# A change to a kernel

A Trainium2 kernel in raw Bass. Each change is traced through the code before it is run; then its result is given, and at the end why.

## The inputs

From the reference program:

~~~python
kernel_name = 'mk_decoder_preln_d1_seqx_r4_f9e012'
~~~

The reference program's inputs, by name, type and shape:

~~~text
x: float32 [1, 2048, 256]
ctx_1024: float32 [1, 1601, 256]
mask_BxSxS2_bf1: bool [1, 2048, 1601]
L0_attn_Wq: float32 [256, 256]
L0_attn_bq: float32 [256]
L0_attn_Wv: float32 [256, 256]
L0_attn_bv: float32 [256]
L0_attn_anomaly_matrix: float32 [256, 256]
L0_xattn_Wq: float32 [256, 256]
L0_xattn_Wkv: float32 [256, 512]
L0_xattn_Wo: float32 [256, 256]
L0_ffn_W1: float32 [4, 256, 1024]
L0_ffn_b1: float32 [4, 1024]
L0_ffn_W2: float32 [4, 1024, 256]
L0_ffn_b2: float32 [4, 256]
L0_ffn_Wg: float32 [256, 4]
L0_ffn_bg: float32 [4]
~~~

## The kernel

This version passes the check below. Parts that the changes do not touch are left out, as marked.

~~~python
from contextlib import ExitStack
import numpy as np
import concourse.bass as bass
from concourse import mybir
ALU = mybir.AluOpType
ACT = mybir.ActivationFunctionType
AX = mybir.AxisListType
F32 = mybir.dt.float32
F32R = mybir.dt.float32r
F16 = mybir.dt.float16
BF16 = mybir.dt.bfloat16
U8 = mybir.dt.uint8
I32 = mybir.dt.int32
U32 = mybir.dt.uint32
P = 128
N = 2048
D = 256
C = D // P
T = N // P
M = 1601
H = 4
HD = D // H
KB = 402
MP = 4 * KB
# ... lines 25 to 27 left out
E = 4
DF = 1024
FC = DF // P
# ... lines 31 to 36 left out
REC = D + 4
BLOCKS = T + E - 1
XROWS = SPARE + E * P
V_TOP = 4096.0
XHALF = 2 * 512
# ... lines 42 to 71 left out
def build(nc, io):
    with ExitStack() as ctx:
        emit(nc, io, ctx)
def emit(nc, io, ctx):
    def sb(name, shape, dt, on=None):
        return (on or ctx).enter_context(nc.sbuf_tensor(name, shape, dt))
    def sem(name):
        return ctx.enter_context(nc.semaphore(name))
    u_dram = nc.dram_tensor("u_dram", [T, P, 2 * C, P], F32, kind="Internal").ap()
    rows_dram = nc.dram_tensor("rows_dram", [XROWS, REC], F32, kind="Internal").ap()
# ... lines 82 to 84 left out
    cross_out = ctx.enter_context(nc.psum_tensor("cross_out", [P, 512], F32))
# ... lines 86 to 96 left out
    bg_row = sb("bg_row", [P, E], F32)
    wg = sb("wg", [P, C, E], F32)
    wq_cross = sb("wq_cross", [P, 2, C, D], F32R)
# ... lines 100 to 107 stand in the diff
    w_stage = sb("w_stage", [P, 2, C * DF], F32, ffn)
    b1_row = sb("b1_row", [P, E * DF], F32, ffn)
    b2_row = sb("b2_row", [P, E * D], F32, ffn)
    rows = sb("rows", [P, RING, REC], F32, ffn)
    xn_f = sb("xn_f", [P, D], F32, ffn)
    xt_f = sb("xt_f", [P, 2, C, P], F32R, ffn)
    hidden = sb("hidden", [P, DF], F32, ffn)
    ht = sb("ht", [P, 2, FC, P], F32R, ffn)
    base_f = sb("base_f", [P, D], F32, ffn)
    out_f = sb("out_f", [P, 2, D], F32, ffn)
    who = sb("who", [P, RING, 1], U32, ffn)
# ... lines 119 to 132 stand in the diff
    vals_self = sb("vals_self", [P, T, 2, D], F32R, keep)
    keys_cross = sb("keys_cross", [P, 2, H, MP], F32R, keep)
    vals_cross = sb("vals_cross", [P, MC, H, 2, HD], F16, keep)
# ... lines 136 to 154 left out
    wk_dup = sb("wk_dup", [P, 2, C, H, 2, HD], F32R, pro2)
    wv_cross = sb("wv_cross", [P, 2, C, D], F32R, pro2)
    ctx_raw = sb("ctx_raw", [P, C, KB], F32, pro2)
    ctx_t = sb("ctx_t", [P, 2, C, MP], F32R, pro2)
    v_f32 = sb("v_f32", [P, MC, D], F32, pro2)
# ... lines 160 to 172 stand in the diff
    xn = sb("xn", [P, D], F32, loop)
# ... lines 174 to 186 stand in the diff
    bs3 = sb("bs3", [P, 6], F32, loop)
    mv3 = sb("mv3", [P, 2], F32, loop)
# ... lines 189 to 196 left out
    xden = sb("xden", [P, 2, H], F32, loop)
    xcoef = sb("xcoef", [P, 3, H], F32, loop)
    logits = sb("logits", [P, E], F32, loop)
# ... lines 200 to 210 stand in the diff
    s_ln = sem("s_ln")
    s_lnd = sem("s_lnd")
# ... lines 213 to 257 left out
    s_used = sem("s_used")
# ... lines 259 to 280 left out
    x_used = sem("x_used")
    o_summed = sem("o_summed")
    o_step = sem("o_step")
    o_ready = sem("o_ready")
    o_flipped = sem("o_flipped")
# ... lines 286 to 309 left out
    routed = sem("routed")
# ... lines 311 to 313 left out
    attention_done = sem("attention_done")
    pad_dest = sem("pad_dest")
    pad_dest_i = sem("pad_dest_i")
    pads_out = sem("pads_out")
    table_step = sem("table_step")
    table_ready = sem("table_ready")
    w_loaded = [sem("w_loaded_even"), sem("w_loaded_odd")]
    b_loaded = sem("b_loaded")
    w_hi = sem("w_hi")
    w_lo = sem("w_lo")
# ... lines 324 to 383 left out
    def _(sp):
        sp.dma_start(x_all[:, :, :], io["x"].rearrange("(t p) d -> p t d", p=P)).then_inc(s_x_in, 16)
        for n, w in enumerate(("WqT", "AT", "WvT")):
            sp.dma_start(w_raw[:, n, :, :], io[w].rearrange("(c p) n -> p c n", p=P)).then_inc(s_w0, 16)
        sp.dma_start(bq_col[:, :], io["bq"].rearrange("(c p) -> p c", p=P), allow_slow_non_contiguous=True).then_inc(s_w0, 16)
        sp.dma_start(bv_row[:, :], bass.AP(io["bv"].tensor, 0, [[0, P], [1, D]])).then_inc(s_w0, 16)
        sp.dma_start(bg_row[:, :], bass.AP(io["bg"].tensor, 0, [[0, P], [1, E]])).then_inc(s_w0, 16)
        sp.dma_start(wg[:, :, :], io["Wg"].rearrange("(c p) e -> p c e", p=P)).then_inc(s_w0, 16)
# ... lines 392 to 397 left out
        wkv = io["Wkv"].rearrange("(c p) n -> p c n", p=P)
        sp.dma_start(w2_raw[:, 0, :, :], wkv[:, :, 0:D]).then_inc(s_w2, 16)
        sp.dma_start(w2_raw[:, 1, :, :], wkv[:, :, D:2 * D]).then_inc(s_w2, 16)
        sp.dma_start(w2_raw[:, 2, :, :], io["xWq"].rearrange("(c p) n -> p c n", p=P)).then_inc(s_w2, 16)
        sp.dma_start(w2_raw[:, 3, :, :], io["Wo"].rearrange("(c p) n -> p c n", p=P)).then_inc(s_w2, 16)
        ctx_v = io["ctxT"].rearrange("(c p) m -> p c m", p=P)
# ... lines 404 to 409 left out
        def loads_a(t):
            sp.dma_start(u_tile[:, :, :].bitcast(F32), u_dram[bass.ds(t, 1), :, :, :].rearrange("a p c s -> p (a c) s")).then_inc(u_loaded, 16)
        def loads_x(t):
            sp.dma_start(x_tile[:, :], io["x"][bass.ds(t * P, P), :]).then_inc(x_loaded, 16)
        def loads_m(t):
            sp.dma_start(mask_tile[:, :], io["mask"][bass.ds(t * P, P), :]).then_inc(mask_loaded, 16)
# ... lines 416 to 418 left out
        def body(j, k):
# ... lines 420 to 422 left out
            if k < T - 1:
                sp.wait_ge(scores_ready, 4 * j + 4)
                loads_a(j + 1)
# ... lines 426 to 433 stand in the diff
                sp.wait_ge(w_hi, n - 1)
                sp.wait_ge(w_lo, n - 1)
            if n < E:
                sp.dma_start(w_stage[:, n % 2, :].rearrange("p (c n) -> p c n", c=C),
                             io["W1"][e].rearrange("(c p) n -> p c n", p=P)).then_inc(w_loaded[n % 2], 16)
# ... lines 439 to 447 stand in the diff
        def load_rows(b, k):
            if k >= 1:
                sp.wait_ge(rows_loaded, 16 * b)
            row = sp.value_load(table[0:1, 0, bass.ds(b, 1)], min_val=0, max_val=XROWS - P)
            sp.dma_start(rows[:, k % RING, :], rows_dram[bass.ds(row, P), :]).then_inc(rows_loaded, 16)
        for b in range(2):
            load_rows(b, b)
        def blocks(b, k):
            if k < BLOCKS - 2:
# ... lines 457 to 461 left out
        sp.wait_ge(f_stored, 16 * BLOCKS)
    @block.gpsimd
    def _(pool):
# ... lines 465 to 469 left out
        pool.iota(token[:, :], pattern=[[0, 1]], base=0, channel_multiplier=1,
                  allow_small_or_imprecise_dtypes=True).then_inc(s_const, 1)
        pool.iota(expert_w[:, :], pattern=[[-1, E]], base=E, channel_multiplier=0,
                  allow_small_or_imprecise_dtypes=True).then_inc(s_const, 1)
        pool.iota(seen[:, :], pattern=[[REGION, E]], base=0, channel_multiplier=0,
                  allow_small_or_imprecise_dtypes=True).then_inc(s_const, 1)
        pool.iota(region_base[:, :], pattern=[[REGION, E]], base=0, channel_multiplier=0,
# ... lines 477 to 483 stand in the diff
        pool.iota(block_no[:, 1, :], pattern=[[P, BLOCKS]], base=0, channel_multiplier=0,
                  allow_small_or_imprecise_dtypes=True).then_inc(s_const, 1)
        pool.wait_ge(s_const, 2)
        pool.affine_select(out=ident[:, :], in_=ident[:, :], compare_op=ALU.not_equal, fill=1.0, base=0,
                           pattern=[[-1, P]], channel_multiplier=1).then_inc(s_const, 1)
        pool.affine_select(out=below[:, :], in_=below[:, :], compare_op=ALU.is_gt, fill=0.0, base=0,
                           pattern=[[1, P]], channel_multiplier=-1).then_inc(s_const, 1)
# ... lines 491 to 498 left out
        pool.partition_all_reduce(v_max[:, 1:2], v_max[:, 0:1], P, bass.bass_isa.ReduceOp.max).then_inc(s_vall, 1)
        pool.wait_ge(s_pro1, 6)
        pool.memset(mask_bias[:, M:MP], PAD_BIAS).then_inc(s_pads, 1)
        pool.memset(pads[:, :], 0.0).then_inc(s_pads, 1)
        pool.wait_ge(s_pads, 2)
        pool.memset(pads[:, D:REC], NOBODY).then_inc(s_pads, 1)
        pool.memset(record[:, D + 1:REC], 0.0).then_inc(s_pads, 1)
        pool.wait_ge(s_pads, 4)
        for n in range(E):
            pool.dma_start(rows_dram[SPARE + n * P:SPARE + (n + 1) * P, :], pads[:, :]).then_inc(s_pad_ok, 16)
        def body(j, k):
            a, b, c = k < T, 1 <= k <= T, k >= 2
            if c:
                if k > 2:
                    pool.wait_ge(routed, 16 * (j - 2))
                pool.wait_ge(x1_copied, j - 1)
                pool.wait_ge(s_pads, 4)
                pool.tensor_copy(record[:, 0:D], x1_old[:, :]).then_inc(record_filled, 1)
            if b:
# ... lines 518 to 526 left out
                pool.tensor_scalar(mask_bias[:, 0:M], mask_tile[:, :], -1.0, MASKED, ALU.add, ALU.mult).then_inc(bias_ready, 1)
            if a:
# ... lines 529 to 531 left out
                pool.tensor_copy(norm_col[:, :], norms[:, bass.ds(j, 1)]).then_inc(norm_ready, 1)
                pool.wait_ge(stats1, 2 * j + 2)
                pool.tensor_tensor(rs1[:, 1:2], rs1[:, 0:1], minus_half[:, 0:1], ALU.pow).then_inc(rstd1, 1)
            if c:
# ... lines 536 to 540 left out
                pool.tensor_copy(record[:, D:D + 1], token[:, :]).then_inc(token_set, 1)
                pool.wait_ge(token_set, j - 1)
                pool.wait_ge(s_pads, 4)
                pool.tensor_scalar(token[:, :], token[:, :], float(P), 1.0, ALU.add, ALU.mult).then_inc(token_next, 1)
# ... lines 545 to 547 left out
                pool.indirect_dma_start(out=rows_dram[:, :], out_offset=bass.IndirectOffsetOnAxis(ap=dest_i[:, 0:1], axis=0),
                                        in_=record[:, :], in_offset=None).then_inc(routed, 16)
        run_pipeline(pool, body)
        for e in range(E):
            pool.wait_ge(pad_dest_i, 1)
# ... lines 553 to 580 left out
    def _(pe):
# ... lines 582 to 702 left out
        def small(use, j, k, ready, value, filled, work):
            pe.wait_ge(ready, value)
            wait_bank(use, j, k)
            work(flip[:, bank(use), :]).then_inc(filled, 1)
        def flip_row(src):
            def work(out):
                for c in range(C):
                    tr = pe.transpose(out[:, c * P:(c + 1) * P], src[:, c * P:(c + 1) * P], ident[:, :])
                return tr
            return work
# ... lines 713 to 723 left out
        def body(j, k):
# ... lines 725 to 776 left out
            if b:
                cross_scores(j, k, 1, 1)
# ... lines 779 to 785 stand in the diff
                self_values(j, k, 2)
            if b:
# ... lines 788 to 790 left out
            if c:
                small(("wo",), j, k, ot_lo, j - 1, wo_ready,
# ... lines 793 to 801 left out
            if c:
                small(("x3",), j, k, xn3_ready, j - 1, x3_flipped, flip_row(xn3))
# ... lines 804 to 809 left out
            if c:
                small(("gate",), j, k, x3t_ready, j - 1, gate_ready, gate)
# ... lines 812 to 831 left out
        def blocks(b, k):
# ... lines 833 to 841 left out
            if k < BLOCKS:
                if k == 0:
                    pe.wait_ge(w_lo, E)
                pe.wait_ge(f_xt_lo, b + 1)
                off = pe.value_load(table[0:1, 1, bass.ds(b, 1)], min_val=0, max_val=(E - 1) * DF)
                for n in range(2):
                    three(scores[:, n, :], lambda a, c: xt_f[:, a, c, :],
                          lambda p, c: w1s[:, p, c, bass.ds(off + n * 512, 512)]).then_inc(f_h, 1)
            if k < BLOCKS - 1:
                flip_x(b + 1, k + 1)
            if k >= 1:
                if k == 1:
                    pe.wait_ge(w_lo, 2 * E)
# ... lines 855 to 866 left out
    def _(act):
        def copy(out, in_, **kw):
            return act.activation(out, in_, ACT.Copy, **kw)
        act.wait_ge(s_w0, 16 * 7)
        for n in range(3):
            copy(w_self[:, n, 0, :, :], w_raw[:, n, :, :]).then_inc(s_wsplit_hi, 1)
        for g in range(GROUPS):
            for c in range(C):
# ... lines 875 to 878 left out
                copy(xt_pro[:, 0, c, :], flip[:, c, :]).then_inc(s_pthi, 1)
# ... lines 880 to 883 left out
            for n in range(4):
                act.wait_ge(s_vt, 4 * g + n + 1)
                copy(vals_self[:, 4 * g + n, 0, :], v_tmp[:, n % 2, :]).then_inc(s_vhi, 1)
            for o in range(C):
# ... lines 888 to 890 left out
                out = self_out if o == 0 else cross_out
# ... lines 892 to 894 left out
        copy(barrier[:, 0:1], ident[:, 0:1]).then_inc(s_pro1, 1)
# ... lines 896 to 898 left out
        for dup in range(2):
            copy(wk_dup[:, 0, :, :, dup, :], w2_raw[:, 0, :, :].rearrange("p c (h d) -> p c h d", h=H)).then_inc(s_w2hi, 1)
        for n, w in ((1, wv_cross), (2, wq_cross), (3, wo_cross)):
            copy(w[:, 0, :, :], w2_raw[:, n, :, :]).then_inc(s_w2hi, 1)
        for g in range(4):
            act.wait_ge(s_ctx, 16 * (g + 1))
            act.wait_ge(s_vsc, 1)
            copy(ctx_t[:, 0, :, g * KB:min((g + 1) * KB, M)], ctx_raw[:, :, 0:min(KB, M - g * KB)]).then_inc(s_ctxhi, 1)
        for g in range(4):
            for h in range(H):
                act.wait_ge(s_k, H * g + h + 1)
                copy(keys_cross[:, 0, h, g * KB:(g + 1) * KB], scores[:, h, 0:KB]).then_inc(s_khi, 1)
        for m in range(MC):
# ... lines 912 to 915 left out
            copy(v_f32[0:rows, m, :], flip[0:rows, m % 2, 0:D]).then_inc(s_vxf, 1)
        act.wait_ge(s_vsc, 4)
        for m in range(MC):
            act.activation(vals_cross[:, m, :, 0, :], v_f32[:, m, :].rearrange("p (h d) -> p h d", h=H), ACT.Copy,
                           scale=v_scale[:, 0:1]).then_inc(s_vxhi, 1)
        act.wait_ge(s_vxlo, MC)
# ... lines 922 to 927 stand in the diff
            act.wait_ge(x_flipped, 16 * t + 4 * h + g + 1)
            if h + g + k > 3 + 0:
# ... lines 930 to 932 left out
            if not (k == 1 and h == 0):
                act.wait_ge(x_used, 16 * t + 4 * h + g - 3)
            copy(ps_cross[0:rows, g, 0, 0:w], flip[0:rows, bank(use), 0:w]).then_inc(x_hi, 1)
        def self_hi(j, k, g):
            act.wait_ge(s_flipped, 4 * j + g + 1)
            if k >= 1:
                act.wait_ge(s_used, 4 * j + g - 3)
            copy(ps_self[:, g, 0, :], flip[:, bank(("s", g)), :]).then_inc(s_hi, 1)
        def body(j, k):
# ... lines 942 to 944 left out
            if b:
                act.wait_ge(xn_flipped, j)
                copy(xt[:, 0, :, :], flip[:, bank(("xn",)), 0:D].rearrange("p (c s) -> p c s", c=C)).then_inc(xt_hi, 1)
            if c:
                cross_hi(j, k, 2, 3)
            if b:
                act.wait_ge(q_ready, j)
# ... lines 952 to 957 stand in the diff
                act.wait_ge(q_flipped, j)
                if k >= 2:
                    act.wait_ge(xs_ready, 8 * (j - 1))
                act.activation(qt[:, :, :], flip[:, bank(("qs",)), :].rearrange("p (h s) -> p h s", h=H), ACT.Copy,
                               scale=HD ** -0.5).then_inc(qt_ready, 1)
# ... lines 963 to 975 left out
                cross_exp(j, k, 0, 0)
            if a:
# ... lines 978 to 991 stand in the diff
            if c:
                act.wait_ge(x3_flipped, j - 1)
                if k > 2:
                    act.wait_ge(gate_ready, j - 2)
                copy(x3t[:, :, :], flip[:, bank(("x3",)), 0:D].rearrange("p (c s) -> p c s", c=C)).then_inc(x3t_ready, 1)
            if b:
                cross_hi(j, k, 1, 1)
                cross_exp(j, k, 2, 0)
# ... lines 1000 to 1005 stand in the diff
                cross_exp(j, k, 3, 1)
        def self_exps(j, k, half):
            if half == 0:
                act.wait_ge(self_max, j + 1)
                if k >= 1:
                    act.wait_ge(s_used, 4 * j)
                    act.wait_ge(x1_ready, j)
            banks = slice(half * NB // 2, (half + 1) * NB // 2)
            act.activation(exp_self[:, half * N // 2:(half + 1) * N // 2].rearrange("p (n s) -> p n s", n=NB // 2),
                           scores[:, banks, :], ACT.Exp, bias=sneg[:, 0:1],
                           accum_out=sden[:, half:half + 1]).then_inc(self_exp, 1)
        def cross_exp(j, k, h, half):
# ... lines 1018 to 1020 left out
                    act.wait_ge(o_step, 3 * (j - 1))
            cols = slice(XHALF, MP) if half else slice(0, XHALF)
# ... lines 1023 to 1039 stand in the diff
                copy(xt_f[:, 0, :, :], self_out[:, 0:D].rearrange("p (c s) -> p c s", c=C)).then_inc(f_xt_hi, 1)
            def gelu(b, n):
                act.wait_ge(f_bias, 2 * b + n + 1)
                cols = slice(n * 512, (n + 1) * 512)
                act.activation(hidden[:, cols], hidden[:, cols], ACT.Gelu).then_inc(f_gelu, 1)
            if k == 0:
                x_hi_f(0)
            if k >= 1:
                for n in range(2):
# ... lines 1049 to 1051 left out
                    copy(ht[:, 0, 4 * n:4 * n + 4, :], flip[:, n, :].rearrange("p (c s) -> p c s", c=4)).then_inc(f_ht_hi, 1)
            if k < BLOCKS:
                gelu(b, 0)
            if k < BLOCKS - 1:
                x_hi_f(b + 1)
            if k < BLOCKS:
# ... lines 1058 to 1060 left out
    def _(dve):
        def low(out, full, hi):
            return dve.tensor_tensor(out, full, hi, ALU.subtract)
# ... lines 1064 to 1070 left out
        dve.tensor_scalar(lnw[:, 0, :], mv_pro[:, :, 1], EPS, None, ALU.add).then_inc(s_lnd, 1)
        for n in range(3):
            dve.wait_ge(s_wsplit_hi, n + 1)
            low(w_self[:, n, 1, :, :], w_raw[:, n, :, :], w_self[:, n, 0, :, :].bitcast(F32)).then_inc(s_wsplit_lo, 1)
        dve.wait_ge(s_ln, 2)
        dve.scalar_tensor_tensor(out=norms[:, :], in0=lnw[:, 1, :], scalar=float(D) ** 0.5, in1=lnw[:, 2, :],
                                 op0=ALU.mult, op1=ALU.mult).then_inc(s_lnd, 1)
        dve.wait_ge(s_lnd, 2)
        dve.tensor_scalar(lnw[:, 3, :], norms[:, :], 1e-9, None, ALU.add).then_inc(s_lnd, 1)
# ... lines 1080 to 1082 left out
        dve.tensor_tensor(lnw[:, 5, :], lnw[:, 4, :], lnw[:, 1, :], ALU.mult).then_inc(s_lnd, 1)
        dve.wait_ge(s_lnd, 5)
        for t in range(T):
            dve.tensor_scalar(x_all[:, t, :], x_all[:, t, :], mv_pro[:, t, 0:1], lnw[:, 5, t:t + 1],
                              ALU.subtract, ALU.mult).then_inc(s_xs, 1)
        for g in range(GROUPS):
            for c in range(C):
                dve.wait_ge(s_pthi, C * g + c + 1)
                low(xt_pro[:, 1, c, :], flip[:, c, :], xt_pro[:, 0, c, :].bitcast(F32)).then_inc(s_ptlo, 1)
            for o in range(C):
                dve.wait_ge(s_qhi, C * g + o + 1)
                cols = slice(g * 512, (g + 1) * 512)
# ... lines 1095 to 1097 left out
            for n in range(4):
# ... lines 1099 to 1102 left out
                dve.tensor_tensor(v_tmp[:, n % 2, :], scores[:, 2 + n // 2, (n % 2) * D:(n % 2 + 1) * D], bv_row[:, :],
                                  ALU.add).then_inc(s_vt, 1)
# ... lines 1105 to 1122 left out
        for dup in range(2):
            dve.wait_ge(s_w2hi, dup + 1)
            for c in range(C):
                op = low(wk_dup[:, 1, c, :, dup, :], w2_raw[:, 0, c, :].rearrange("p (h d) -> p h d", h=H),
# ... lines 1127 to 1129 left out
        for n, w in ((1, wv_cross), (2, wq_cross), (3, wo_cross)):
            dve.wait_ge(s_w2hi, 2 + n)
            low(w[:, 1, :, :], w2_raw[:, n, :, :], w[:, 0, :, :].bitcast(F32)).then_inc(s_w2lo, 1)
        for g in range(4):
            dve.wait_ge(s_ctxhi, g + 1)
            cols = slice(g * KB, min((g + 1) * KB, M))
            low(ctx_t[:, 1, :, cols], ctx_raw[:, :, 0:min(KB, M - g * KB)], ctx_t[:, 0, :, cols].bitcast(F32)).then_inc(s_ctxlo, 1)
        for g in range(4):
            for h in range(H):
                dve.wait_ge(s_khi, H * g + h + 1)
                cols = slice(g * KB, (g + 1) * KB)
                low(keys_cross[:, 1, h, cols], scores[:, h, 0:KB], keys_cross[:, 0, h, cols].bitcast(F32)).then_inc(s_klo, 1)
        dve.wait_ge(s_vxf, MC)
        dve.tensor_reduce(v_max[:, 0:1], v_f32[:, :, :], AX.XY, ALU.max, apply_absolute_value=True).then_inc(s_vmax, 1)
        dve.wait_ge(s_vall, 2)
        dve.tensor_scalar(v_max[:, 2:3], v_max[:, 1:2], 1e-30, 1.0 / V_TOP, ALU.max, ALU.mult).then_inc(s_vsc, 1)
# ... lines 1146 to 1148 left out
        for m in range(MC):
            dve.wait_ge(s_vxhi, m + 1)
            dve.wait_ge(s_vsc, 4)
            dve.scalar_tensor_tensor(out=vals_cross[:, m, :, 1, :], in0=v_f32[:, m, :].rearrange("p (h d) -> p h d", h=H),
                                     scalar=v_scale[:, 0:1], in1=vals_cross[:, m, :, 0, :], op0=ALU.mult,
                                     op1=ALU.subtract).then_inc(s_vxlo, 1)
# ... lines 1155 to 1160 stand in the diff
            w = len(XG[g]) * P
            rows = P if g < NG - 1 else MLAST
            dve.wait_ge(x_hi, 16 * t + 4 * h + g + 1)
            low(ps_cross[0:rows, g, 1, 0:w], flip[0:rows, bank(use), 0:w], ps_cross[0:rows, g, 0, 0:w]).then_inc(x_lo, 1)
        def self_lo(j, k, g):
            dve.wait_ge(s_hi, 4 * j + g + 1)
            low(ps_self[:, g, 1, :], flip[:, bank(("s", g)), :], ps_self[:, g, 0, :].bitcast(F32)).then_inc(s_lo, 1)
        def part_max(j, k, n):
            dve.wait_ge(scores_ready, 4 * j + n + 1)
            dve.tensor_reduce(smax[:, n:n + 1], scores[:, n, :], AX.X, ALU.max).then_inc(max_part, 1)
        def cross_max(j, k, h, half):
# ... lines 1172 to 1179 left out
            cols = slice(2 * half * KB, 2 * (half + 1) * KB)
            dve.tensor_tensor_reduce(exp_cross[:, h % 2, cols].rearrange("p (n s) -> p n s", n=2),
                                     scores[:, 2 * half:2 * half + 2, 0:KB],
                                     mask_bias[:, cols].rearrange("p (n s) -> p n s", n=2), -1.0,
                                     xneg[:, h % 2, 0:1] if half else MAX_CAP, ALU.add, ALU.min,
                                     xneg[:, h % 2, half:half + 1]).then_inc(xmax if half else xmax_a, 1)
        def body(j, k):
# ... lines 1187 to 1189 left out
            if b:
                dve.wait_ge(xt_hi, j)
                low(xt[:, 1, :, :], flip[:, bank(("xn",)), 0:D].rearrange("p (c s) -> p c s", c=C),
# ... lines 1193 to 1197 left out
            if b:
                dve.wait_ge(qs_hi, j)
                low(qs[:, :, 1, :], flip[:, bank(("xq",)), 0:D].rearrange("p (h d) -> p h d", h=H),
# ... lines 1201 to 1206 stand in the diff
                part_max(j, k, 2)
            if c:
                cross_lo(j, k, 3, 1)
                cross_lo(j, k, 3, 2)
            if a:
                part_max(j, k, 3)
                dve.wait_ge(max_part, 4 * j + 4)
                dve.tensor_reduce(sneg[:, 0:1], smax[:, :], AX.X, ALU.max, negate=True).then_inc(self_max, 1)
# ... lines 1215 to 1219 left out
                cross_max(j, k, 0, 0)
            if a:
# ... lines 1222 to 1227 stand in the diff
                dve.wait_ge(o_step, 3 * (j - 1) - 2)
                dve.reciprocal(xcoef[:, 0, :], xcoef[:, 2, :]).then_inc(o_step, 1)
# ... lines 1230 to 1241 stand in the diff
                cross_max(j, k, 1, 0)
            if a:
# ... lines 1244 to 1246 left out
            if a:
                dve.wait_ge(self_exp, 2 * j + 2)
                dve.tensor_tensor(ssum[:, :], sden[:, 0:1], sden[:, 1:2], ALU.add).then_inc(sum_ready, 1)
# ... lines 1250 to 1253 left out
                dve.tensor_tensor(scoef[:, 1:2], scoef[:, 0:1], norm_col[:, :], ALU.mult).then_inc(coef_step, 1)
            if c:
                dve.wait_ge(ot_hi, j - 1)
                low(ot[:, 1, :, :], flip[:, bank(("o",)), 0:D].rearrange("p (c s) -> p c s", c=C),
                    ot[:, 0, :, :].bitcast(F32)).then_inc(ot_lo, 1)
# ... lines 1259 to 1264 stand in the diff
                dve.wait_ge(x_loaded, 16 * (j + 1))
                if k >= 1:
                    dve.wait_ge(x1_copied, j)
                dve.scalar_tensor_tensor(out=x1[:, :], in0=self_out[:, 0:D], scalar=scoef[:, 1:2], in1=x_tile[:, :],
                                         op0=ALU.mult, op1=ALU.add).then_inc(x1_ready, 1)
                dve.wait_ge(x1_ready, j + 1)
                dve.bn_stats(bs1[:, :], x1[:, :]).then_inc(stats1, 1)
            if c:
                dve.wait_ge(wo_ready, j - 1)
                dve.wait_ge(record_filled, j - 1)
                dve.tensor_tensor(record[:, 0:D], flip[:, bank(("wo",)), 0:D], record[:, 0:D], ALU.add).then_inc(x2_ready, 1)
                dve.wait_ge(x2_ready, j - 1)
                dve.bn_stats(bs3[:, :], record[:, 0:D]).then_inc(stats3, 1)
            if a:
# ... lines 1279 to 1281 left out
                dve.tensor_scalar(rs1[:, 0:1], mv1[:, 1:2], EPS, None, ALU.add).then_inc(stats1, 1)
            if b:
                cross_lo(j, k, 0, 2)
            if c:
                dve.wait_ge(stats3, 2 * (j - 1) - 1)
# ... lines 1287 to 1292 stand in the diff
                dve.wait_ge(rstd3, j - 1)
                dve.tensor_scalar(xn3[:, :], record[:, 0:D], mv3[:, 0:1], rs3[:, 1:2], ALU.subtract,
                                  ALU.mult).then_inc(xn3_ready, 1)
# ... lines 1296 to 1298 left out
            if a:
                dve.wait_ge(rstd1, j + 1)
                dve.tensor_scalar(xn[:, :], x1[:, :], mv1[:, 0:1], rs1[:, 1:2], ALU.subtract, ALU.mult).then_inc(xn_ready, 1)
# ... lines 1302 to 1310 left out
            if c:
                gates(j, k, 2)
# ... lines 1313 to 1318 stand in the diff
                cross_max(j, k, 3, 1)
                cross_lo(j, k, 2, 1)
            if c:
                destination(j, k)
        def gates(j, k, part):
            def after(n):
                dve.wait_ge(gate_step, 6 * (j - 2) + n)
            if part == 0:
                dve.wait_ge(gate_ready, j - 1)
                dve.tensor_tensor(logits[:, :], flip[:, bank(("gate",)), 0:E], bg_row[:, :], ALU.add).then_inc(logits_ready, 1)
                dve.wait_ge(logits_ready, j - 1)
                dve.tensor_reduce(gsc[:, 0, 0:1], logits[:, :], AX.X, ALU.max).then_inc(gate_step, 1)
            elif part == 1:
                after(1)
                dve.scalar_tensor_tensor(out=gsc[:, 1, :], in0=logits[:, :], scalar=gsc[:, 0, 0:1], in1=expert_w[:, :],
                                         op0=ALU.is_equal, op1=ALU.mult).then_inc(gate_step, 1)
                after(2)
                dve.tensor_reduce(gsc[:, 2, 0:1], gsc[:, 1, :], AX.X, ALU.max).then_inc(gate_step, 1)
            else:
                after(3)
                dve.tensor_scalar(gsc[:, 3, 0:1], gsc[:, 2, 0:1], 0.0, float(E), ALU.is_equal, ALU.mult).then_inc(gate_step, 1)
                after(4)
                dve.tensor_tensor(gsc[:, 4, 0:1], gsc[:, 3, 0:1], gsc[:, 2, 0:1], ALU.add).then_inc(gate_step, 1)
# ... lines 1342 to 1347 left out
        def ranks(j, k):
            dve.wait_ge(rank_ready, j - 1)
            dve.tensor_tensor(rank_e[:, :], flip[:, bank(("rank",)), 0:E], seen[:, :], ALU.add).then_inc(rank_added, 1)
            dve.wait_ge(rank_added, j - 1)
            dve.tensor_tensor(seen[:, :], flip[:, bank(("rank",)), E:2 * E], seen[:, :], ALU.add).then_inc(rank_used, 1)
        def destination(j, k):
            dve.tensor_tensor_reduce(gsc[:, 5, :], rank_e[:, :], onehot[:, :], 1.0, 0.0, ALU.mult, ALU.add,
                                     dest[:, 0:1]).then_inc(dest_step, 1)
            dve.wait_ge(dest_step, j - 1)
            if k > 2:
                dve.wait_ge(routed, 16 * (j - 2))
            dve.tensor_copy(dest_i[:, :], dest[:, :]).then_inc(dest_ready, 1)
        run_pipeline(dve, body)
        dve.wait_ge(s_pads, 4)
        dve.wait_ge(rank_used, T)
# ... lines 1363 to 1379 stand in the diff
            step(dve.tensor_tensor(ends[:, e:e + 1], ends[:, e - 1:e], need[:, e:e + 1], ALU.add))
# ... lines 1381 to 1388 stand in the diff
                                      op0=ALU.mult, op1=ALU.add))
        dve.tensor_copy(table[:, 0, :], tab[:, 3, :]).then_inc(table_ready, 1)
        step(dve.tensor_scalar(tab[:, 4, :], tab[:, 0, :], float(E - 1), float(DF), ALU.min, ALU.mult))
        dve.tensor_copy(table[:, 1, :], tab[:, 4, :]).then_inc(table_ready, 1)
        dve.wait_ge(table_ready, 2)
# ... lines 1394 to 1410 stand in the diff
            if k >= 1:
                dve.wait_ge(f_mean, b)
# ... lines 1413 to 1420 left out
            dve.tensor_scalar(rs_f[:, 0:1], mv_f[:, 1:2], EPS, None, ALU.add).then_inc(f_eps, 1)
        def normalise(b, k):
# ... lines 1423 to 1425 left out
            dve.tensor_scalar(xn_f[:, :], rows[:, k % RING, 0:D], mv_f[:, 0:1], rs_f[:, 1:2], ALU.subtract,
                              ALU.mult).then_inc(f_xn, 1)
        def blocks(b, k):
            def x_lo_f(b):
                dve.wait_ge(f_xt_hi, b + 1)
                low(xt_f[:, 1, :, :], self_out[:, 0:D].rearrange("p (c s) -> p c s", c=C),
# ... lines 1432 to 1438 left out
            if k >= 1:
                for n in range(2):
                    dve.wait_ge(f_ht_hi, 2 * (b - 1) + n + 1)
                    low(ht[:, 1, 4 * n:4 * n + 4, :], flip[:, n, :].rearrange("p (c s) -> p c s", c=4),
# ... lines 1443 to 1445 left out
            if k < BLOCKS:
                off = dve.value_load(table[0:1, 1, bass.ds(b, 1)], min_val=0, max_val=(E - 1) * DF)
                for n in range(2):
# ... lines 1449 to 1451 left out
                    dve.tensor_tensor(hidden[:, n * 512:(n + 1) * 512], scores[:, n, :],
                                      b1_row[:, bass.ds(off + n * 512, 512)], ALU.add).then_inc(f_bias, 1)
# ... lines 1454 to 1457 left out
            if k >= 1:
# ... lines 1459 to 1461 left out
                dve.tensor_tensor(base_f[:, :], rows[:, (k - 1) % RING, 0:D], b2_row[:, bass.ds(off2, D)],
                                  ALU.add).then_inc(f_base, 1)
# ... lines 1464 to 1467 left out
                dve.tensor_tensor(out_f[:, (k - 1) % 2, :], cross_out[:, 0:D], base_f[:, :], ALU.add).then_inc(f_out, 1)
        run_blocks(dve, blocks)
def kernel(**inputs):
# ... lines 1471 to 1496 left out
    arrays, io = {}, {}
    for name, a in laid_out.items():
        arrays[name] = _np.ascontiguousarray(a)
        io[name] = nc.dram_tensor(name, arrays[name].shape, _mybir.dt.from_np(arrays[name].dtype), kind="ExternalInput").ap()
    io["out"] = nc.dram_tensor("out", (N, D), F32, kind="ExternalOutput").ap()
# ... lines 1502 to 1504 left out
~~~

## The check

Each version is built for the chip and then run in the instruction-level simulator with its race detector on. The run must end, and the outputs must be finite and agree with the reference within bounds. A version can fail by a data race, a semaphore race, a deadlock, NaN or inf, wrong values, a read of memory that it has not written, or a refusal by the build. The simulator fills memory that was never written with NaN and refuses most reads of bytes that still belong to an earlier tile. The race detector takes semaphore waits and drains, with what follows from them, as order. Queue order serves between TensorE's matmuls and transposes, except in the row-tile case below; on another engine it does not order a compute instruction's write after an earlier compute instruction's read, whatever the distance. It also counts as data races, when nothing orders them, two engines on one PSUM bank and 32-partition quadrant, reads included; two matmuls from different row tiles of one tiling mode into one bank and quadrant; and two Pool instructions in which different Q7 cores both read or both write the same 16 partitions, the cores being counted from each operand's start partition. A wait on an engine's compute instruction covers its earlier compute instructions. Most reads of SBUF or PSUM bytes last written under another tensor's name are refused, padding included.

## Change 1, to the kernel above

~~~diff
--- before.py
+++ after.py
@@ -100,8 +100,15 @@
     wo_cross = sb("wo_cross", [P, 2, C, D], F32R)
     region_base = sb("region_base", [P, E], F32)
     lane = sb("lane", [P, 1], F32)
-    sixteenth = sb("sixteenth", [P, E, T], F32)
+    sixteenth = sb("sixteenth", [P, T], F32)
     block_no = sb("block_no", [P, 2, BLOCKS], F32)
+    count = sb("count", [P, E], F32)
+    over = sb("over", [P, E, T], F32)
+    need = sb("need", [P, E], F32)
+    ends = sb("ends", [P, E], F32)
+    past = sb("past", [P, BLOCKS, E], F32)
+    tab = sb("tab", [P, 5, BLOCKS], F32)
+    table = sb("table", [P, 3, BLOCKS], I32)
     ffn = ExitStack()
     w1s = sb("w1s", [P, 2, C, E * DF], F32R, ffn)
     w2s = sb("w2s", [P, 2, FC, E * D], F32R, ffn)
@@ -119,14 +126,6 @@
     bs_f = sb("bs_f", [P, 6], F32, ffn)
     mv_f = sb("mv_f", [P, 2], F32, ffn)
     rs_f = sb("rs_f", [P, 2], F32, ffn)
-    count = sb("count", [P, E], F32, ffn)
-    over = sb("over", [P, E, T], F32, ffn)
-    need = sb("need", [P, E], F32, ffn)
-    ends = sb("ends", [P, E], F32, ffn)
-    past = sb("past", [P, BLOCKS, E], F32, ffn)
-    past_n = sb("past_n", [P, BLOCKS, E], F32, ffn)
-    tab = sb("tab", [P, 5, BLOCKS], F32, ffn)
-    table = sb("table", [P, 3, BLOCKS], I32, ffn)
     ffn.close()
     keep = ctx.enter_context(ExitStack())
     keys_self = sb("keys_self", [P, 2, C, N], F32R, keep)
@@ -160,13 +159,13 @@
     v_max = sb("v_max", [P, 4], F32, pro2)
     pro2.close()
     loop = ExitStack()
+    exp_self = sb("exp_self", [P, N], F32, loop)
+    ps_self = sb("ps_self", [P, 4, 2, 512], F32R, loop)
     u_tile = sb("u_tile", [P, 2 * C, P], F32R, loop)
     x_tile = sb("x_tile", [P, D], F32, loop)
     mask_tile = sb("mask_tile", [P, M], U8, loop)
     mask_bias = sb("mask_bias", [P, MP], BF16, loop)
-    exp_self = sb("exp_self", [P, N], F32, loop)
     exp_cross = sb("exp_cross", [P, 2, MP], F32, loop)
-    ps_self = sb("ps_self", [P, 4, 2, 512], F32R, loop)
     ps_cross = sb("ps_cross", [P, 4, 2, 512], F16, loop)
     x1 = sb("x1", [P, D], F32, loop)
     x1_old = sb("x1_old", [P, D], F32, loop)
@@ -174,13 +173,10 @@
     xt = sb("xt", [P, 2, C, P], F32R, loop)
     qs = sb("qs", [P, H, 2, HD], F32R, loop)
     qt = sb("qt", [P, H, P], F32R, loop)
-    o_sum = sb("o_sum", [P, H, HD], F32, loop)
-    o_tile = sb("o_tile", [P, D], F32, loop)
+    o_tile = sb("o_tile", [P, H, HD], F32, loop)
     ot = sb("ot", [P, 2, C, P], F32R, loop)
-    record = sb("record", [P, REC], F32, loop)
     xn3 = sb("xn3", [P, D], F32, loop)
     x3t = sb("x3t", [P, C, P], F32, loop)
-    pads = sb("pads", [P, REC], F32, loop)
     bs1 = sb("bs1", [P, 6], F32, loop)
     mv1 = sb("mv1", [P, 2], F32, loop)
     rs1 = sb("rs1", [P, 2], F32, loop)
@@ -200,11 +196,13 @@
     gsc = sb("gsc", [P, 6, E], F32, loop)
     onehot = sb("onehot", [P, E], F32, loop)
     onehot16 = sb("onehot16", [P, E], BF16, loop)
+    rank_e = sb("rank_e", [P, E], F32, loop)
+    record = sb("record", [P, REC], F32, loop)
+    pads = sb("pads", [P, REC], F32, loop)
+    pad_i = sb("pad_i", [P, 2 * E], U32, loop)
+    pad_f = sb("pad_f", [P, 2 * E], F32, loop)
     dest = sb("dest", [P, 1], F32, loop)
     dest_i = sb("dest_i", [P, 1], U32, loop)
-    rank_e = sb("rank_e", [P, E], F32, loop)
-    pad_i = sb("pad_i", [P, 2 * E], U32, loop)
-    pad_f = sb("pad_f", [P, 2 * E], F32, loop)
     loop.close()
     s_w0 = sem("s_w0")
     s_xstat = sem("s_xstat")
@@ -426,8 +424,7 @@
                 sp.wait_ge(x1_ready, j + 1)
                 loads_x(j + 1)
         run_pipeline(sp, body)
-        sp.wait_ge(attention_done, 3)
-        sp.wait_ge(routed, 16 * T)
+        sp.wait_ge(s_used, 4 * T)
         for n in range(2 * E):
             e = n % E
             if n >= 2:
@@ -439,9 +436,10 @@
             else:
                 sp.dma_start(w_stage[:, n % 2, :].rearrange("p (c n) -> p c n", c=FC),
                              io["W2"][e].rearrange("(c p) n -> p c n", p=P)).then_inc(w_loaded[n % 2], 16)
-            if n == 1:
+            if n == E + 1:
+                sp.wait_ge(attention_done, 3)
+                sp.dma_start(b2_row[:, :], bass.AP(io["b2"].tensor, 0, [[0, P], [1, E * D]])).then_inc(b_loaded, 16)
                 sp.dma_start(b1_row[:, :], bass.AP(io["b1"].tensor, 0, [[0, P], [1, E * DF]])).then_inc(b_loaded, 16)
-                sp.dma_start(b2_row[:, :], bass.AP(io["b2"].tensor, 0, [[0, P], [1, E * D]])).then_inc(b_loaded, 16)
         sp.wait_ge(s_pad_ok, 16 * E)
         sp.wait_ge(pads_out, 16 * E)
         sp.wait_ge(table_ready, 3)
@@ -477,7 +475,7 @@
                   allow_small_or_imprecise_dtypes=True).then_inc(s_const, 1)
         pool.iota(lane[:, :], pattern=[[0, 1]], base=0, channel_multiplier=1,
                   allow_small_or_imprecise_dtypes=True).then_inc(s_const, 1)
-        pool.iota(sixteenth[:, :, :], pattern=[[0, E], [P, T]], base=0, channel_multiplier=0,
+        pool.iota(sixteenth[:, :], pattern=[[P, T]], base=0, channel_multiplier=0,
                   allow_small_or_imprecise_dtypes=True).then_inc(s_const, 1)
         pool.iota(block_no[:, 0, :], pattern=[[1, BLOCKS]], base=0, channel_multiplier=0,
                   allow_small_or_imprecise_dtypes=True).then_inc(s_const, 1)
@@ -779,7 +777,7 @@
             if a:
                 self_values(j, k, 1)
             if c:
-                small(("o",), j, k, o_ready, j - 1, o_flipped, flip_row(o_tile))
+                small(("o",), j, k, o_ready, j - 1, o_flipped, flip_row(o_tile[:, :, :].rearrange("p h d -> p (h d)")))
             if b:
                 cross_flip(j, k, 0, 0)
             if a:
@@ -922,6 +920,14 @@
         act.wait_ge(s_klo, 4 * H)
         copy(barrier[:, 2:3], ident[:, 0:1]).then_inc(s_pro1, 1)
         act.wait_ge(s_pro1, 6)
+        def weights_hi(n):
+            e = n % E
+            act.wait_ge(w_loaded[n % 2], 16 * (n // 2 + 1))
+            if n < E:
+                copy(w1s[:, 0, :, e * DF:(e + 1) * DF], w_stage[:, n % 2, :].rearrange("p (c n) -> p c n", c=C)).then_inc(w_hi, 1)
+            else:
+                act.wait_ge(x_used, 16 * T)
+                copy(w2s[:, 0, :, e * D:(e + 1) * D], w_stage[:, n % 2, :].rearrange("p (c n) -> p c n", c=FC)).then_inc(w_hi, 1)
         def cross_hi(j, k, h, g):
             use = ("x", h, g)
             t = j - stage_of(use)
@@ -952,6 +958,8 @@
                 if k >= 2:
                     act.wait_ge(q_flipped, j - 1)
                 copy(qs[:, :, 0, :], flip[:, bank(("xq",)), 0:D].rearrange("p (h d) -> p h d", h=H)).then_inc(qs_hi, 1)
+            if k == T:
+                weights_hi(0)
             if c:
                 cross_hi(j, k, 3, 0)
             if b:
@@ -978,14 +986,23 @@
                 self_hi(j, k, 3)
             if b:
                 cross_exp(j, k, 0, 1)
+            if k == T:
+                weights_hi(1)
+            if k == T + 1:
+                weights_hi(4)
             if c:
                 act.wait_ge(o_flipped, j - 1)
                 copy(ot[:, 0, :, :], flip[:, bank(("o",)), 0:D].rearrange("p (c s) -> p c s", c=C)).then_inc(ot_hi, 1)
+            if k == T + 1:
+                weights_hi(5)
             if b:
                 cross_hi(j, k, 0, 0)
                 cross_exp(j, k, 1, 0)
                 cross_hi(j, k, 0, 1)
                 cross_exp(j, k, 1, 1)
+            if k == T:
+                weights_hi(2)
+            if b:
                 cross_hi(j, k, 0, 2)
                 cross_hi(j, k, 0, 3)
                 cross_hi(j, k, 1, 0)
@@ -1000,6 +1017,9 @@
                 cross_hi(j, k, 1, 2)
                 cross_exp(j, k, 2, 1)
                 cross_hi(j, k, 1, 3)
+            if k == T:
+                weights_hi(3)
+            if b:
                 cross_hi(j, k, 2, 0)
                 cross_hi(j, k, 2, 1)
                 cross_exp(j, k, 3, 0)
@@ -1023,17 +1043,10 @@
             act.activation(exp_cross[:, h % 2, cols], exp_cross[:, h % 2, cols], ACT.Exp, bias=xneg[:, h % 2, 1:2],
                            scale=-1.0, accum_out=xden[:, half, h:h + 1]).then_inc(xexp, 1)
         run_pipeline(act, body)
-        act.wait_ge(s_used, 4 * T)
-        act.wait_ge(x_used, 16 * T)
         copy(barrier[:, 0:1], ident[:, 0:1]).then_inc(attention_done, 1)
+        for n in (E + 2, E + 3):
+            weights_hi(n)
         act.wait_ge(attention_done, 3)
-        for n in range(2 * E):
-            e = n % E
-            act.wait_ge(w_loaded[n % 2], 16 * (n // 2 + 1))
-            if n < E:
-                copy(w1s[:, 0, :, e * DF:(e + 1) * DF], w_stage[:, n % 2, :].rearrange("p (c n) -> p c n", c=C)).then_inc(w_hi, 1)
-            else:
-                copy(w2s[:, 0, :, e * D:(e + 1) * D], w_stage[:, n % 2, :].rearrange("p (c n) -> p c n", c=FC)).then_inc(w_hi, 1)
         def blocks(b, k):
             def x_hi_f(b):
                 act.wait_ge(f_x_flipped, b + 1)
@@ -1155,6 +1168,15 @@
         dve.wait_ge(s_vxlo, MC)
         dve.tensor_copy(barrier[:, 3:4], ident[:, 0:1]).then_inc(s_pro1, 2)
         dve.wait_ge(s_pro1, 6)
+        def weights_lo(n):
+            e = n % E
+            dve.wait_ge(w_hi, n + 1)
+            if n < E:
+                w, cols, ch = w1s, slice(e * DF, (e + 1) * DF), C
+            else:
+                w, cols, ch = w2s, slice(e * D, (e + 1) * D), FC
+            low(w[:, 1, :, cols], w_stage[:, n % 2, :].rearrange("p (c n) -> p c n", c=ch),
+                w[:, 0, :, cols].bitcast(F32)).then_inc(w_lo, 1)
         def cross_lo(j, k, h, g):
             use = ("x", h, g)
             t = j - stage_of(use)
@@ -1201,6 +1223,8 @@
                     qs[:, :, 0, :].bitcast(F32)).then_inc(qs_lo, 1)
             if a:
                 part_max(j, k, 1)
+            if k == T:
+                weights_lo(0)
             if c:
                 cross_lo(j, k, 3, 0)
             if a:
@@ -1222,6 +1246,8 @@
                 self_lo(j, k, 1)
             if b:
                 cross_max(j, k, 0, 1)
+            if k == T:
+                weights_lo(1)
             if c:
                 dve.wait_ge(xexp, 8 * (j - 1))
                 dve.tensor_tensor(xcoef[:, 2, :], xden[:, 0, :], xden[:, 1, :], ALU.add).then_inc(o_step, 1)
@@ -1230,12 +1256,14 @@
                 dve.wait_ge(o_step, 3 * (j - 1) - 1)
                 dve.tensor_scalar(xcoef[:, 1, :], xcoef[:, 0, :], v_scale[:, 1:2], None, ALU.mult).then_inc(o_step, 1)
                 dve.wait_ge(x_used, 16 * (j - 1))
-                dve.tensor_reduce(o_sum[:, :, :], cross_out[:, :].rearrange("p (h two d) -> p h d two", h=H, two=2),
+                dve.tensor_reduce(o_tile[:, :, :], cross_out[:, :].rearrange("p (h two d) -> p h d two", h=H, two=2),
                                   AX.X, ALU.add).then_inc(o_summed, 1)
                 dve.wait_ge(o_step, 3 * (j - 1))
                 dve.wait_ge(o_summed, j - 1)
-                dve.tensor_tensor(o_tile[:, :].rearrange("p (h d) -> p h d", h=H), o_sum[:, :, :],
+                dve.tensor_tensor(o_tile[:, :, :], o_tile[:, :, :],
                                   xcoef[:, 1, :].unsqueeze(2).broadcast_to([P, H, HD]), ALU.mult).then_inc(o_ready, 1)
+            if k == T + 1:
+                weights_lo(4)
             if a:
                 self_lo(j, k, 2)
             if b:
@@ -1259,6 +1287,8 @@
             if b:
                 cross_lo(j, k, 0, 0)
                 cross_lo(j, k, 0, 1)
+            if k == T:
+                weights_lo(2)
             if a:
                 dve.wait_ge(coef_step, 2 * j + 2)
                 dve.wait_ge(s_used, 4 * j + 4)
@@ -1287,6 +1317,8 @@
                 dve.bn_aggr(mv3[:, :], bs3[:, :]).then_inc(mean3, 1)
                 dve.wait_ge(mean3, j - 1)
                 dve.tensor_scalar(rs3[:, 0:1], mv3[:, 1:2], EPS, None, ALU.add).then_inc(stats3, 1)
+            if k == T + 1:
+                weights_lo(5)
             if b:
                 cross_lo(j, k, 0, 3)
             if c:
@@ -1313,6 +1345,8 @@
             if b:
                 cross_lo(j, k, 1, 3)
                 cross_lo(j, k, 2, 0)
+            if k == T:
+                weights_lo(3)
             if c:
                 ranks(j, k)
             if b:
@@ -1363,17 +1397,14 @@
         dve.tensor_scalar(pad_f[:, 0:E], seen[:, :], lane[:, 0:1], None, ALU.add).then_inc(pad_dest, 1)
         dve.wait_ge(pad_dest, 1)
         dve.tensor_copy(pad_i[:, 0:E], pad_f[:, 0:E]).then_inc(pad_dest_i, 1)
-        dve.wait_ge(pad_dest_i, 1)
-        dve.wait_ge(pads_out, 16 * E)
         dve.tensor_copy(barrier[:, 1:2], ident[:, 0:1]).then_inc(attention_done, 2)
-        dve.wait_ge(attention_done, 3)
         steps = [0]
         def step(op):
             steps[0] += 1
             op.then_inc(table_step, 1)
             dve.wait_ge(table_step, steps[0])
         step(dve.tensor_tensor(count[:, :], seen[:, :], region_base[:, :], ALU.subtract))
-        step(dve.tensor_tensor(over[:, :, :], count[:, :].unsqueeze(2).broadcast_to([P, E, T]), sixteenth[:, :, :], ALU.is_gt))
+        step(dve.tensor_tensor(over[:, :, :], count[:, :].unsqueeze(2).broadcast_to([P, E, T]), sixteenth[:, :].unsqueeze(1).broadcast_to([P, E, T]), ALU.is_gt))
         step(dve.tensor_reduce(need[:, :], over[:, :, :], AX.X, ALU.add))
         step(dve.tensor_copy(ends[:, 0:1], need[:, 0:1]))
         for e in range(1, E):
@@ -1381,8 +1412,8 @@
         step(dve.tensor_tensor(past[:, :, :], block_no[:, 0, :].unsqueeze(2).broadcast_to([P, BLOCKS, E]),
                                ends[:, :].unsqueeze(1).broadcast_to([P, BLOCKS, E]), ALU.is_ge))
         step(dve.tensor_reduce(tab[:, 0, :], past[:, :, :], AX.X, ALU.add))
-        step(dve.tensor_tensor(past_n[:, :, :], past[:, :, :], need[:, :].unsqueeze(1).broadcast_to([P, BLOCKS, E]), ALU.mult))
-        step(dve.tensor_reduce(tab[:, 1, :], past_n[:, :, :], AX.X, ALU.add))
+        step(dve.tensor_tensor(past[:, :, :], past[:, :, :], need[:, :].unsqueeze(1).broadcast_to([P, BLOCKS, E]), ALU.mult))
+        step(dve.tensor_reduce(tab[:, 1, :], past[:, :, :], AX.X, ALU.add))
         step(dve.scalar_tensor_tensor(out=tab[:, 2, :], in0=tab[:, 0, :], scalar=float(REGION), in1=block_no[:, 1, :],
                                       op0=ALU.mult, op1=ALU.add))
         step(dve.scalar_tensor_tensor(out=tab[:, 3, :], in0=tab[:, 1, :], scalar=-float(P), in1=tab[:, 2, :],
@@ -1394,17 +1425,9 @@
         step(dve.tensor_scalar(tab[:, 4, :], tab[:, 0, :], float(E - 1), float(D), ALU.min, ALU.mult))
         dve.tensor_copy(table[:, 2, :], tab[:, 4, :]).then_inc(table_ready, 1)
         dve.wait_ge(table_ready, 3)
-        def split_lo(n):
-            e = n % E
-            dve.wait_ge(w_hi, n + 1)
-            if n < E:
-                w, cols, ch = w1s, slice(e * DF, (e + 1) * DF), C
-            else:
-                w, cols, ch = w2s, slice(e * D, (e + 1) * D), FC
-            low(w[:, 1, :, cols], w_stage[:, n % 2, :].rearrange("p (c n) -> p c n", c=ch),
-                w[:, 0, :, cols].bitcast(F32)).then_inc(w_lo, 1)
-        for n in range(2 * E):
-            split_lo(n)
+        for n in range(E + 2, 2 * E):
+            weights_lo(n)
+        dve.wait_ge(attention_done, 3)
         dve.wait_ge(b_loaded, 32)
         def statistics(b, k):
             dve.wait_ge(rows_loaded, 16 * (b + 1))
~~~

### Trace

1. Hunks in order.
 - `sixteenth` shrinks to [P, T]. `count` to `table` leave `ffn` for the persistent area, and `past_n` goes.
 - In `loop`, `exp_self` and `ps_self` move first, `o_sum` is dropped, `o_tile` becomes [P, H, HD], and `record` and `pads` move late, in front of `pad_i` and `pad_f`.
 - SP: `attention_done` and `routed` waits become `s_used >= 4*T`. The bias loads move to n == E+1 behind `attention_done`.
 - Pool: the iota shape. PE: a view of `o_tile`.
 - ACT and DVE: `weights_hi` and `weights_lo` 0 to 5 enter the bodies at k == T and T+1, and 6 and 7 follow.
 - DVE: in-place `o_tile` and `past`. Waits on `pad_dest_i` and `pads_out` are removed, and `attention_done` is awaited later.

2. Space. `count` 16, `over` 256, `need` 16, `ends` 16, `past` 19*4*4 = 304, `tab` 380, `table` 228: 1216 bytes added. `sixteenth` gives back 192 and `o_sum` 1024. The loop-phase net is 0 before padding. The full total cannot be formed from the printed lines.

3. Overlay, counted from the `ffn` base. `w1s` is 0–65536, `w2s` to 131072, `w_stage` to 147456, `b1_row` to 163840, `b2_row` to 167936; then `rows` and about 18 KiB of small tiles.
 Printed `keep`: `keys_self` 0–32768, `vals_self` to 65536, `keys_cross` 51456 bytes to 116992, `vals_cross` 13*4*2*64*2 = 13312 to 130304. If the omitted lines add nothing to `keep`, `exp_self` is 130304–138496 and `ps_self` ends at 154880. `w_stage` then lies wholly in those two.

4. Is `w_stage` free when SP writes it? `sp.wait_ge(s_used, 4 * T)` = 64 is the last of the self-value matmuls. These consume `ps_self`, which comes from transposes of `exp_self`. The DVE and ACT writers of `ps_self` precede through `s_hi` and `s_lo`. At k = T = 16, `a` is false, so nothing touches either again. Free.

5. `w1s` lies on `keys_self` and `vals_self`. ACT writes it after `w_loaded`, hence after `s_used` 64, and PE's score matmuls precede that in PE order. `w2s` lies on `keys_cross`, `vals_cross` and 768 bytes of `exp_self`. `act.wait_ge(x_used, 16 * T)` = 256 stands before its first write. Both halves are ordered.

6. Can the weight chain deadlock? n = 0, 1 load without weight waits. n = 2 needs w_hi, w_lo >= 1; n = 3 needs 2; n = 4 needs 3; n = 5 needs 4.
 - At k = T, ACT runs hi(0) after `qs_hi`, hi(1) after `cross_exp(0,1)`, hi(2) after `cross_exp(1,1)`, hi(3) after `cross_hi(1,3)`.
 - DVE runs lo(0) before `cross_lo(3,0)`, lo(1) after `cross_max(0,1)`, lo(2) after `cross_lo(0,1)`, lo(3) after `cross_lo(2,0)`. Load 3 needs only lo(0) and lo(1), so ACT passes hi(3) and reaches `cross_hi(2,0)`, which lo(3)'s predecessor awaits.
 - At T+1, hi(4) needs `x_used` 256. The next printed ACT work is the `o_flipped` wait, which itself depends on that count, so every `cross_hi` must come earlier. lo(4) follows `o_ready`; hi(5) follows `ot_hi`, and lo(5) follows the `rs3` work.
 No cycle appears in the printed lines.

7. SP stops at n = 5 for `attention_done` 3, after issuing load 5. ACT adds 1 after its pipeline and DVE adds 2 after the pad indices; neither needs load 6 first. Loads 6 and 7 then serve hi/lo 6 and 7. `w_loaded[0]` is asked for 16, 32, 48, 64 with one load per slot in flight. The counts meet.

8. Biases cover the rest of `ps_self`, `u_tile`, `x_tile`, the masks and part of `exp_cross`. ACT's `attention_done` follows `x_used` 256, and DVE's follows its pipeline. Pool's mask writes reach DVE through `bias_ready`. `xn_f` and `xt_f` are written after DVE's and ACT's own `attention_done` waits.

9. `o_tile` is now written by the reduction. Could that meet PE's flip of the previous tile? DVE's previous trip did `dve.wait_ge(ot_hi, j - 1)`, and ACT gave that after `o_flipped`. Closed. The multiply in place has identical input and output elements and waits on `o_summed`. `past` in place is separated by `step`.

10. PE reads `table` after `pe.wait_ge(f_xt_lo, b + 1)`, which DVE gives after building the table, so the earlier `w_lo` does no harm. The `sixteenth` broadcast has the form already used on `ends`.

11. Removed waits. `pads_out` on DVE covered the pad scatters' reads of `pads` and `pad_i`. Their new addresses follow `ot`, `xn3` and `x3t`, past about 198000, while `ffn` ends near 190600 for a small RING; RING itself is left out. `record` is equally clear of it. SP still awaits `pads_out`.

12. `routed` on SP did a second thing. Pool's scatter `pool.indirect_dma_start(out=rows_dram[:, :], ...).then_inc(routed, 16)` writes token rows, and SP's `load_rows` reads `rows_dram[bass.ds(row, P), :]`. Which wait now orders the last scatter before the read?
 - Pool at j = 17: `routed >= 16*(j-2)` = 240. DVE in `destination`: also 240.
 - The sixteenth scatter brings the count to 256, and no printed line now awaits 256.
 - Before `load_rows`, SP has `s_pad_ok` 64, `pads_out` 64, `table_ready` 3. `attention_done` comes from ACT and DVE, neither of which awaits the scatter's completion.

13. Does `pads_out` imply it? The pad scatters are issued after the last routed one on Pool's queue. The Trainium skill's DMA page says that two DMAs through one queue are not ordered in their writes, and that the completion semaphore is the ordering an author has. Its strongly ordered increment orders data within an SDMA engine. Queue position alone thus gives no wait, and whether `pads_out` implies it is left open. Pool's lines after `pool.wait_ge(pad_dest_i, 1)` are left out; a `routed` wait there would close this, and none is printed.

14. Weighing. Layout, weight chain and in-place edits hold. The one access in doubt is `load_rows` against the sixteenth routed scatter in DRAM: its own wait was deleted, and whether `pads_out` replaces it is open. If it does not, blocks containing tokens of the last tile would be read unordered. The expected first failure is a data race on `rows_dram`, subject to the unseen Pool lines.

Verdict before the run: it fails with a data race (chance of passing: 35 in 100).

### Result

The version deadlocked.

~~~text
DeadlockException: Deadlock detected!
simulate(): machine quiescent with 17 timeline(s) still parked — deadlock:
  Core 0: DVE waits for ACT, ACT waits for DVE.
  Core 0: DVE is stuck at I-16380 (TensorTensor, kernel.py:1076): w_hi (S
~~~

## Trying a fix

DVE is parked at line 1076, the subtraction inside `low`, on `w_hi`; the awaited count and ACT's own line are cut off. So a `weights_lo` is stuck, most likely `weights_lo(1)` at k == T. It needs `w_hi` 2, which ACT gives in `weights_hi(1)`, after `cross_exp` of head 0. That function holds `act.wait_ge(o_step, 3 * (j - 1))`: 45 at j = 16 (its guard is left out, likely head 0). DVE has reached 42; the last three increments follow the added `weights_lo(1)`. Each engine waits for the other, a cycle that step 6 missed. The split must follow those increments; after `o_ready` it still precedes the `ot_hi` wait. Separately, step 12's unreplaced `routed` 256 wait is needed before `load_rows`.

~~~diff
--- before.py
+++ after.py
@@ -441,4 +441,5 @@
                 sp.dma_start(b2_row[:, :], bass.AP(io["b2"].tensor, 0, [[0, P], [1, E * D]])).then_inc(b_loaded, 16)
                 sp.dma_start(b1_row[:, :], bass.AP(io["b1"].tensor, 0, [[0, P], [1, E * DF]])).then_inc(b_loaded, 16)
+        sp.wait_ge(routed, 16 * T)
         sp.wait_ge(s_pad_ok, 16 * E)
         sp.wait_ge(pads_out, 16 * E)
@@ -1247,6 +1248,4 @@
             if b:
                 cross_max(j, k, 0, 1)
-            if k == T:
-                weights_lo(1)
             if c:
                 dve.wait_ge(xexp, 8 * (j - 1))
@@ -1263,4 +1262,6 @@
                 dve.tensor_tensor(o_tile[:, :, :], o_tile[:, :, :],
                                   xcoef[:, 1, :].unsqueeze(2).broadcast_to([P, H, HD]), ALU.mult).then_inc(o_ready, 1)
+            if k == T:
+                weights_lo(1)
             if k == T + 1:
                 weights_lo(4)
~~~

DVE now raises `o_step` to 45 before asking for `w_hi` 2, so ACT can pass both halves of head 0 and run `weights_hi(1)`. Load 3 still finds `w_lo` 2 before `weights_hi(3)`. The `routed` count ends at 256, independent of the weight chain, so SP's late wait can be met and orders the last token scatter. The remaining risks are left-out placements of later `cross_max` calls and an overlay race that the deadlock hid. Chance of passing: 77 in 100.

The patched version passed the check.

The pass bears out the cycle: of the two changes only the move of `weights_lo(1)` can lift a deadlock, since the other adds a wait. The left-out guard stays a guess, and no chip ran this version. The words "independent of the weight chain" are not right: DVE reaches its last `destination` only after `weights_lo(4)` and `weights_lo(5)`. The late wait can be met because SP issues loads 4 and 5 before it. The `routed` hunk guesses at left-out Pool lines: the try's "is needed before `load_rows`" is unproven. If another wait covers the scatter, it is surplus order.

## Why change 1 failed

The deciding rule comes from the code: each engine meets its waits in program order, so two engines hang when each needed increment lies behind the other's wait. Before the change every weight split followed the pipeline, so no `w_hi` wait could stand in front of an `o_step` increment. A chip would hang too: the Trainium skill's page on hangs lists unsatisfiable semaphore waits first (not run).

The trace in hindsight. Step 6 failed. It listed "hi(1) after `cross_exp(0,1)`" and "lo(1) after `cross_max(0,1)`", then concluded "No cycle appears in the printed lines" without opening `cross_exp`. Setting that helper's printed `o_step` wait beside the increments that the diff shows directly below `weights_lo(1)` gives the cycle. Step 14 repeated the conclusion when it counted the weight chain among the things that hold.

Steps 12 and 13 forecast a race on `rows_dram`. The first run deadlocked, and the patched version again waits for `routed` 256 before `load_rows`. A left-out Pool wait on `routed` might put the scatter's completion before `pads_out`. For a chip, step 13's point stands against relying on queue position: the skill's DMA page does not order writes of two DMAs by queue.

To carry over. When a cross-engine producer and consumer pair is inserted into an existing pipeline, follow every wait that precedes the producer, those inside helpers included, and check that none needs, directly or through a third engine, an increment which the consumer's engine issues after the new wait.
